# Chunk-state scan, injection and read-out regrouped to two pairs per step, with the scan and gather buffers laid out again

A Trainium2 kernel in raw Bass, reviewed for correctness before it was run.

## The reference

~~~python
import numpy as np
import jax
import jax.numpy as jnp
def _softmax(x, axis=-1):
    return jax.nn.softmax(x, axis=axis)
def _gelu(x):
    return jax.nn.gelu(x, approximate=True)
def _silu(x):
    return jax.nn.silu(x)
def _sigmoid(x):
    return jax.nn.sigmoid(x)
def _layernorm(x, axis=-1, eps=1e-05):
    m = jnp.mean(x, axis=axis, keepdims=True)
    v = jnp.var(x, axis=axis, keepdims=True)
    return (x - m) / jnp.sqrt(v + eps)
def _scatter_add(tgt, idx, src, axis=0):
    return tgt.at[idx].add(src)
def _segment_sum(src, seg, n):
    return jax.ops.segment_sum(src, seg, n)
kernel_name = 'mk_prb_d1_jaxref_r8_9cd6d6'
def setup_inputs(seed: int=0):
    np.random.seed(seed)
    _w = jnp.asarray
    def _L0_attn_setup():
        import jax, jax.numpy as jnp
        import numpy as np
        D_MODEL = 128
        HIDDEN = 256
        D_STATE = 16
        KERN = 3
        BATCH = 2
        SEQ = 256
        def _layernorm(x, g, b, eps=1e-05):
            m = jnp.mean(x, axis=-1, keepdims=True)
            v = jnp.var(x, axis=-1, keepdims=True)
            return (x - m) * jax.lax.rsqrt(v + eps) * g + b
        key = jax.random.key(seed)
        ks = jax.random.split(key, 10)
        w_scale = 0.02
        return {'x': jax.random.normal(ks[0], (BATCH, SEQ, D_MODEL), jnp.float32), 'W_x': jax.random.normal(ks[1], (HIDDEN, D_MODEL), jnp.float32) * w_scale, 'b_x': jnp.zeros((HIDDEN,), jnp.float32), 'W_g': jax.random.normal(ks[2], (HIDDEN, D_MODEL), jnp.float32) * w_scale, 'b_g': jnp.zeros((HIDDEN,), jnp.float32), 'conv_w': jax.random.normal(ks[3], (HIDDEN, 1, KERN), jnp.float32) * 0.3, 'conv_b': jnp.zeros((HIDDEN,), jnp.float32), 'A_raw': jax.random.normal(ks[4], (HIDDEN, D_STATE), jnp.float32), 'B_ssm': jax.random.normal(ks[5], (HIDDEN, D_STATE), jnp.float32), 'C_ssm': jax.random.normal(ks[6], (HIDDEN, D_STATE), jnp.float32), 'W_dt': jax.random.normal(ks[7], (HIDDEN, D_MODEL), jnp.float32) * w_scale, 'b_dt': jnp.zeros((HIDDEN,), jnp.float32), 'W_out': jax.random.normal(ks[8], (D_MODEL, HIDDEN), jnp.float32) * w_scale, 'b_out': jnp.zeros((D_MODEL,), jnp.float32), 'ln_g': jnp.ones((D_MODEL,), jnp.float32), 'ln_b': jnp.zeros((D_MODEL,), jnp.float32)}
    _L0_attn_in = _L0_attn_setup()
    def _L0_ffn_setup():
        import jax, jax.numpy as jnp
        import numpy as np
        HIDDEN = 128
        NUM_EXPERTS = 8
        TOP_K = 2
        B, S = (2, 256)
        key = jax.random.key(seed)
        k1, k2, k3, k4, k5 = jax.random.split(key, 5)
        d, dff, E = (HIDDEN, 4 * HIDDEN, NUM_EXPERTS)
        x = jax.random.normal(k1, (B, S, d), dtype=jnp.float32)
        W1 = jax.random.normal(k2, (E, d, dff), dtype=jnp.float32) * (1.0 / np.sqrt(d))
        b1 = jax.random.normal(k3, (E, dff), dtype=jnp.float32) * 0.01
        W2 = jax.random.normal(k4, (E, dff, d), dtype=jnp.float32) * (1.0 / np.sqrt(dff))
        b2 = jax.random.normal(k5, (E, d), dtype=jnp.float32) * 0.01
        return {'x': x, 'W1': W1, 'b1': b1, 'W2': W2, 'b2': b2}
    _L0_ffn_in = _L0_ffn_setup()
    _d = {'L0_attn_x': _L0_attn_in['x'], 'L0_attn_W_x': _L0_attn_in['W_x'], 'L0_attn_b_x': _L0_attn_in['b_x'], 'L0_attn_W_g': _L0_attn_in['W_g'], 'L0_attn_b_g': _L0_attn_in['b_g'], 'L0_attn_conv_w': _L0_attn_in['conv_w'], 'L0_attn_conv_b': _L0_attn_in['conv_b'], 'L0_attn_A_raw': _L0_attn_in['A_raw'], 'L0_attn_B_ssm': _L0_attn_in['B_ssm'], 'L0_attn_C_ssm': _L0_attn_in['C_ssm'], 'L0_attn_W_dt': _L0_attn_in['W_dt'], 'L0_attn_b_dt': _L0_attn_in['b_dt'], 'L0_attn_W_out': _L0_attn_in['W_out'], 'L0_attn_b_out': _L0_attn_in['b_out'], 'L0_attn_ln_g': _L0_attn_in['ln_g'], 'L0_attn_ln_b': _L0_attn_in['ln_b'], 'L0_ffn_W1': _L0_ffn_in['W1'], 'L0_ffn_b1': _L0_ffn_in['b1'], 'L0_ffn_W2': _L0_ffn_in['W2'], 'L0_ffn_b2': _L0_ffn_in['b2']}
    _x0 = _d['L0_attn_x']
    _d['L0_attn_x'] = jax.random.normal(jax.random.fold_in(jax.random.key(seed), 1), (32, 256, 128), dtype=_x0.dtype)
    del _x0
    return _d
def reference(L0_attn_x, L0_attn_W_x, L0_attn_b_x, L0_attn_W_g, L0_attn_b_g, L0_attn_conv_w, L0_attn_conv_b, L0_attn_A_raw, L0_attn_B_ssm, L0_attn_C_ssm, L0_attn_W_dt, L0_attn_b_dt, L0_attn_W_out, L0_attn_b_out, L0_attn_ln_g, L0_attn_ln_b, L0_ffn_W1, L0_ffn_b1, L0_ffn_W2, L0_ffn_b2):
    def _L0_attn_ref(x, W_x, b_x, W_g, b_g, conv_w, conv_b, A_raw, B_ssm, C_ssm, W_dt, b_dt, W_out, b_out, ln_g, ln_b):
        import jax, jax.numpy as jnp
        import numpy as np
        D_MODEL = 128
        HIDDEN = 256
        D_STATE = 16
        KERN = 3
        BATCH = 2
        SEQ = 256
        def _layernorm(x, g, b, eps=1e-05):
            m = jnp.mean(x, axis=-1, keepdims=True)
            v = jnp.var(x, axis=-1, keepdims=True)
            return (x - m) * jax.lax.rsqrt(v + eps) * g + b
        u = jnp.einsum('bld,hd->blh', x, W_x) + b_x
        g = jax.nn.sigmoid(jnp.einsum('bld,hd->blh', x, W_g) + b_g)
        pad = conv_w.shape[-1] // 2
        h = jax.lax.conv_general_dilated(jnp.transpose(u, (0, 2, 1)), conv_w, window_strides=(1,), padding=[(pad, pad)], feature_group_count=conv_w.shape[0], dimension_numbers=('NCH', 'OIH', 'NCH')) + conv_b[None, :, None]
        h = jnp.transpose(h, (0, 2, 1))
        u = u * g + h * (1.0 - g)
        dt = jax.nn.softplus(jnp.einsum('bld,hd->blh', x, W_dt) + b_dt).mean(axis=(0, 1))
        dt = jnp.clip(dt, 0.001, 2.0)
        A = -jax.nn.softplus(A_raw)
        A_d = jnp.exp(A * dt[:, None])
        B_d = (A_d - 1.0) / (A + 1e-06) * B_ssm
        Bsz, L, H = u.shape
        S = A_d.shape[1]
        def step(carry, u_t):
            new = A_d[None] * carry + B_d[None] * u_t[:, :, None]
            y_t = jnp.einsum('bhs,hs->bh', new, C_ssm)
            return (new, y_t)
        init = jnp.zeros((Bsz, H, S), dtype=u.dtype)
        _, ys = jax.lax.scan(step, init, jnp.transpose(u, (1, 0, 2)))
        y = jnp.transpose(ys, (1, 0, 2))
        out = jnp.einsum('blh,dh->bld', y, W_out) + b_out
        return _layernorm(x + out, ln_g, ln_b)
    def _L0_ffn_ref(x, W1, b1, W2, b2):
        import jax, jax.numpy as jnp
        import numpy as np
        HIDDEN = 128
        NUM_EXPERTS = 8
        TOP_K = 2
        B, S = (2, 256)
        Bm, Sm, d = x.shape
        E = W1.shape[0]
        x_flat = x.reshape(-1, d)
        h = jnp.mod(x_flat[:, :TOP_K].sum(axis=1).astype(jnp.int32), E)
        sel = jnp.stack([h, jnp.mod(h + 1, E)], axis=1)
        def step(acc, params):
            e, W1e, b1e, W2e, b2e = params
            w = jnp.any(sel == e, axis=1).astype(x.dtype) / TOP_K
            y = jnp.maximum(x_flat @ W1e + b1e, 0.0) @ W2e + b2e
            return (acc + w[:, None] * y, None)
        init = jnp.zeros_like(x_flat)
        out_flat, _ = jax.lax.scan(step, init, (jnp.arange(E), W1, b1, W2, b2))
        return out_flat.reshape(Bm, Sm, d)
    x = L0_attn_x
    xn = _layernorm(x, axis=-1)
    x = x + _L0_attn_ref(xn, L0_attn_W_x, L0_attn_b_x, L0_attn_W_g, L0_attn_b_g, L0_attn_conv_w, L0_attn_conv_b, L0_attn_A_raw, L0_attn_B_ssm, L0_attn_C_ssm, L0_attn_W_dt, L0_attn_b_dt, L0_attn_W_out, L0_attn_b_out, L0_attn_ln_g, L0_attn_ln_b) + _L0_ffn_ref(xn, L0_ffn_W1, L0_ffn_b1, L0_ffn_W2, L0_ffn_b2)
    return x
_drawn_inputs = setup_inputs
def setup_inputs(seed=0):
    import zlib
    import numpy as np
    out = dict(_drawn_inputs(seed))
    spreads = {'L0_attn_b_x': (0.0, 0.1),
     'L0_attn_b_g': (0.0, 0.8),
     'L0_attn_conv_b': (0.0, 0.1),
     'L0_attn_b_dt': (0.0, 2.0),
     'L0_attn_b_out': (0.0, 0.1),
     'L0_attn_ln_g': (1.0, 0.2),
     'L0_attn_ln_b': (0.0, 0.1)}
    factors = {'L0_attn_W_g': 5.976, 'L0_attn_W_dt': 64.0, 'L0_ffn_b1': 23.194, 'L0_ffn_b2': 8.0}
    for name, (base, spread) in spreads.items():
        noise = np.random.default_rng([zlib.crc32(name.encode()), seed]).standard_normal(out[name].shape)
        drawn = base * np.exp(spread * noise) if base else spread * noise
        out[name] = jnp.asarray(drawn.astype(out[name].dtype))
    for name, factor in factors.items():
        out[name] = (out[name] * factor).astype(out[name].dtype)
    return out
~~~

## The kernel before

This version passed the check below.

Parts that the change does not touch are left out, as marked.

~~~python
from contextlib import ExitStack
import concourse.bass as bass
from concourse import mybir
ALU = mybir.AluOpType
ACT = mybir.ActivationFunctionType
AX_X = mybir.AxisListType.X
F32 = mybir.dt.float32
F32R = mybir.dt.float32r
BF16 = mybir.dt.bfloat16
I32 = mybir.dt.int32
U32 = mybir.dt.uint32
P = 128
Q = 32
NQ = P // Q
FT = 256
EPS = 1e-5
SOFT = 20.0
DT_MIN, DT_MAX = 0.001, 2.0
def ssm_moe_layer(nc, x, W_x, b_x, W_g, b_g, conv_w, conv_b, A_raw, B_ssm, C_ssm, W_dt, b_dt,
                  W_out, b_out, ln_g, ln_b, W1, b1, W2, b2, out):
    B, L, D = x.shape
    H, S = A_raw.shape
    E, _, DFF = W1.shape
    assert D == P and H % P == 0 and DFF % P == 0 and L % P == 0
    NTOK = B * L
    NT = NTOK // P
    HB = H // P
    KB = DFF // P
    NC = L // Q
    BC = B * NC
    CH = 512
    NCH = NTOK // CH
    TPC = CH // P
    NG = P // NQ
    NPAIR = HB * NG // 2
    PPB = NG // 2
    MAXT = (NTOK + E * (FT - 1)) // FT
    ROWS = (MAXT + 2) * FT
    QT = 4
    TQ = NT // QT
    NACT = 11
    GB = 4
    NGATE = B // GB
    FH = FT // P
    NPM = 6
    AVF = 3
    NYP = 8
    with ExitStack() as ctx:
        def sb(name, shape, dt=F32):
            return ctx.enter_context(nc.sbuf_tensor(name, shape, dt))
        def sem(name):
            return ctx.enter_context(nc.semaphore(name))
        xs_dram = nc.dram_tensor("sorted_tokens", [ROWS, D], F32).ap()
        ys_dram = nc.dram_tensor("sorted_outputs", [ROWS, D], F32).ap()
        RA = sb("RA", [P, NTOK])
        RB = sb("RB", [P, HB, NTOK])
        RC = sb("RC", [P, HB, NTOK])
        XN = RA[:, :].rearrange("p (t d) -> p t d", d=D)
        UT = [RA[:, :].rearrange("p (g c) -> p g c", g=NG), RC[:, 0, :].rearrange("p (g c) -> p g c", g=NG)]
        YT = [RC[:, 1, :], RA[:, :]]
        INTRA = RB[:, 0, :].rearrange("p (g m) -> p g m", m=P)
        NGRP = HB * NG
        INJ = RB[:, 1, 0:NGRP * NQ * S].rearrange("p (g m) -> p g m", m=NQ * S)
        READ = RB[:, 1, NGRP * NQ * S:NGRP * NQ * S + NPAIR * P].rearrange("p (r m) -> p r m", m=P)
        RR = sb("RR", [P, 7 * CH], F32R)
        xh = [RR[:, s * CH:(s + 1) * CH] for s in range(2)]
        xl = [RR[:, (2 + s) * CH:(3 + s) * CH] for s in range(2)]
        PW = RR[:, 4 * CH:4 * CH + 2 * 3 * HB * P].rearrange("p (v j m) -> p v j m", v=2, m=P)
        W1h = [RR[:, o * DFF:(o + 1) * DFF] for o in (0, 1, 4)]
        W1l = [RR[:, o * DFF:(o + 1) * DFF] for o in (2, 3, 5)]
        XT = RR[:, 6 * DFF:6 * DFF + 2 * FT]
        XTF = sb("XTF", [P, FT])
        AR = sb("AR", [P, 11 * CH])
        xin = [AR[:, s * CH:(s + 1) * CH].rearrange("p (t d) -> p t d", d=D) for s in range(2)]
        mb = [AR[:, (2 + s) * CH:(3 + s) * CH] for s in range(2)]
        eb = [AR[:, (4 + s) * CH:(5 + s) * CH] for s in range(2)]
        junk = AR[:, 6 * CH:7 * CH]
        W2S = [AR[:, s * DFF:(s + 1) * DFF].rearrange("p (k d) -> p k d", k=KB) for s in range(3)]
        W1RAW = [AR[:, 3 * CH:4 * CH], AR[:, 9 * CH:10 * CH], AR[:, 10 * CH:11 * CH]]
        def raw_slot(k):
            return k + 1 if k < 2 else 0 if k == 2 else k % 3
        def raw_loads(k):
            return sum(raw_slot(j) == raw_slot(k) for j in range(k + 1))
        HID = [AR[:, (4 + 2 * n) * CH:(6 + 2 * n) * CH].rearrange("p (k t) -> p k t", k=KB) for n in range(2)]
        XSIN = AR[:, 8 * CH:8 * CH + FT].rearrange("p (h d) -> p h d", h=FH)
        YSB = AR[:, 8 * CH + FT:9 * CH].rearrange("p (h d) -> p h d", h=FH)
        TG = AR[:, 9 * CH:11 * CH]
        identity = sb("identity", [P, P])
        vrows = sb("vrows", [8 + E * KB, P])
        VC = sb("VC", [P, 8 + E * KB])
# ... lines 91 to 119 left out
        tsi = sb("tsi", [P, E + 1], I32)
        cmask = sb("cmask", [P, B * NC], BF16)
        A32 = sb("A32", [P, NPAIR])
        AP2 = sb("AP2", [P, 2, NPAIR])
        half4 = sb("half4", [P, 2, NQ])
        half = sb("half", [P, 2])
        jv = sb("jv", [P, Q + 1])
        jr = sb("jr", [P, Q])
        FST = [sb(f"FST{k}", [P, 8, 6]) for k in range(2)]
        fs = [[sb(f"fs{n}_{k}", [P, 8]) for n in range(5)] for k in range(3)]
        o = [0]
        def carve(region, n, dt=F32):
            a = region[:, o[0]:o[0] + n]
            o[0] += n
            return a if dt == F32 else a.bitcast(dt)
        RC1 = RC[:, 1, :]
        ZERO = carve(RC1, 10 * D)
        ST = carve(RC1, NT * 6).rearrange("p (t k) -> p t k", k=6)
        lt = [carve(RC1, NT) for _ in range(12)]
        ti = carve(RC1, NT, I32)
        OH = carve(RC1, E * NT // 2, BF16)
        PI = carve(RC1, E * NT)
        PA = carve(RC1, E * NT)
        ONE = carve(RC1, E * NT)
        ULT = carve(RC1, P // 2, BF16)
        ONEB = carve(RC1, P // 2, BF16)
        e9 = carve(RC1, E + 1)
        ts9 = carve(RC1, E + 1)
        e8 = [carve(RC1, E) for _ in range(5)]
        e8i = carve(RC1, E, I32)
        WRAW = carve(RC1, (3 * HB + HB) * D).rearrange("p (j d) -> p j d", d=D)
        NS2 = HB * S * (Q + 1)
        o[0] = 0
        EX = carve(RC1, NS2).rearrange("p (b s j) -> p b s j", b=HB, s=S)
        ER = carve(RC1, HB * S * Q).rearrange("p (b s j) -> p b s j", b=HB, s=S)
        KP = carve(RC1, HB * (2 * Q - 1)).rearrange("p (b j) -> p b j", b=HB)
        TA = carve(RC1, HB * (Q + 1) * Q)
        TB = carve(RC1, HB * (Q + 1) * Q)
        D0 = [AR[:, n * BC:(n + 1) * BC] for n in range(2)]
        SX = [AR[:, (2 + n) * BC:(3 + n) * BC] for n in range(2)]
        TB8 = 8
        NB8 = NT // TB8
        TC = TB8 * D
        def batch(region, k):
            return region[:, k * TC:(k + 1) * TC].rearrange("p (t d) -> p t d", d=D)
        NAR = NB8 // 2
        GA = [batch(AR[:, 2 * CH:], n) for n in range(NAR)] + [batch(RB[:, 0, 0:NTOK // 2], n) for n in range(NB8 - NAR)]
        TH = NTOK // 4
        VV = [batch(RB[:, 1, o4:], k) for o4 in (0, 2 * TH, TH, 3 * TH) for k in range(2)]
        assert NB8 == 8 and NG * P == NTOK // 2 and NG * NQ * S == NTOK // 4 and PPB * P == NTOK // 4
        PS = ctx.enter_context(nc.psum_tensor("PS", [P, 8, 512], F32))
        ps = [PS[:, n, :] for n in range(8)]
        lng_b = lng[:, :].rearrange("p (o d) -> p o d", o=1).broadcast_to([P, TB8, D])
        def vpsum(n, t):
            return ps[(2 * n + t // 4) % 8][:, (t % 4) * D:(t % 4 + 1) * D]
        s_x = [sem(f"x_loaded_{q}") for q in range(QT)]
        s_small = sem("small_loaded")
        s_wraw = sem("weights_loaded")
        s_const = sem("pool_constants")
        s_dve = sem("vector_chain")
        s_act = sem("scalar_chain")
        s_lnv = sem("variance_ready")
        s_lny = sem("rstd_estimate_ready")
        s_nmr = sem("scales_ready")
        s_nrm = sem("xn_quarter_ready_vector")
        s_nra = sem("xn_quarter_ready_scalar")
        s_wsh = sem("w1_high_ready")
        s_step = sem("pool_steps")
        s_step2 = sem("vector_steps")
        s_fg = sem("last_scaled")
        s_fp = sem("last_part_normalised_vector")
        s_actl = sem("last_log_ready")
        s_wt = sem("weights_transposed")
        s_wh = sem("weights_high_ready")
        s_wl = sem("weights_low_ready")
        s_vt = sem("vectors_transposed")
        s_vc = sem("vectors_ready")
        s_zero = sem("zero_tile_ready")
        s_fill = sem("sorted_tokens_cleared")
        s_oh = sem("one_hot_ready")
# ... lines 200 to 226 left out
        s_tt = sem("sorted_tile_transposed")
        s_xtr = sem("sorted_tile_in_place")
        s_xlo = sem("sorted_tile_low_ready")
        s_m1 = [sem(f"expert_{n}_hidden") for n in "ab"]
        s_re = [sem(f"expert_{n}_relu") for n in "ab"]
        s_m2 = sem("expert_output_summed")
        s_ysb = sem("expert_output_in_sbuf")
        s_yad = sem("expert_bias_added")
        s_yst = sem("expert_output_stored")
        s_inj = sem("injection_ready")
        s_d0 = sem("decay_row_ready")
        s_scan = sem("states_ready")
        s_yps = sem("pair_output_ready")
        s_yev = sem("pair_output_in_sbuf")
        s_ytr = sem("y_piece_transposed")
        s_gat = [sem(f"expert_outputs_gathered_{n}") for n in range(NB8)]
        s_xr = [sem(f"x_reloaded_{n}") for n in range(NB8)]
        s_po = sem("projection_out_ready")
        s_xa = sem("xn_again_ready")
# ... lines 246 to 258 left out
        ZR = 10
        XSR = ROWS // P
        NZ = -(-XSR // ZR)
        YR = (ROWS - NTOK) // P
# ... lines 263 to 273 left out
        NSMALL = len(small)
        def gate_cols(n):
            return slice(n * GB * L, (n + 1) * GB * L)
        def expert_bounds(eng):
            eng.wait_ge(s_bnd, 1)
            return [0] + [eng.value_load(tsi[0:1, e:e + 1], min_val=e, max_val=MAXT) for e in range(1, E + 1)]
        block = ctx.enter_context(nc.Block())
        @block.sync
        def _(sp):
            sp.sem_inc(s_yst, 16)
            for q in range(QT):
                sp.dma_start(XN[:, q * TQ:(q + 1) * TQ, :], x_v[:, q * TQ:(q + 1) * TQ, :]).then_inc(s_x[q], 16)
            for dst, src in small:
                sp.dma_start(dst, src, allow_slow_non_contiguous=True).then_inc(s_small, 16)
            sp.wait_ge(s_zero, 1)
            for n in range(NZ):
                w = min(ZR, XSR - n * ZR) * D
                sp.dma_start(xs_z[:, n * ZR * D:n * ZR * D + w], ZERO[:, 0:w]).then_inc(s_fill, 16)
            sp.dma_start(ys_dram[NTOK:ROWS, :].rearrange("(p r) d -> p (r d)", p=P)[:, 0:ZR * D], ZERO).then_inc(s_fill, 16)
            sp.dma_start(ys_dram[NTOK:ROWS, :].rearrange("(p r) d -> p (r d)", p=P)[:, ZR * D:], ZERO[:, 0:YR * D - ZR * D]
                         ).then_inc(s_fill, 16)
# ... lines 295 to 325 left out
            for g in range(E):
                if 1 <= g < E - 1:
                    sp.wait_ge(s_m2, bounds[g])
                    load_w2(g + 2)
                for k in w1_before.get(g, []):
# ... lines 331 to 340 left out
            for n in range(NB8):
                if n % (NB8 // 2) == 0:
                    sp.wait_ge(s_yps, PPB if n == 0 else NPAIR)
                sp.dma_start(VV[n], x_v[:, n * TB8:(n + 1) * TB8, :]).then_inc(s_xr[n], 16)
            for n in range(NB8):
# ... lines 346 to 349 left out
                sp.dma_start(out_v[:, n * TB8:(n + 1) * TB8, :], VV[n]).then_inc(s_out, 16)
            sp.wait_ge(s_out, 16 * NB8)
        @block.gpsimd
        def _(pool):
            nc.gpsimd.memset(ZERO, 0.0).then_inc(s_zero, 1)
            nc.gpsimd.iota(jv[:, :], [[1, Q + 1]], base=0, channel_multiplier=0,
                           allow_small_or_imprecise_dtypes=True).then_inc(s_jv, 1)
            nc.gpsimd.iota(jr[:, :], [[-1, Q]], base=Q - 1, channel_multiplier=0,
                           allow_small_or_imprecise_dtypes=True).then_inc(s_jv, 1)
            nc.gpsimd.memset(identity[:, :], 0.0).then_inc(s_const, 1)
            nc.gpsimd.memset(ULT, 1.0).then_inc(s_const, 1)
            nc.gpsimd.memset(cmask[:, :], 1.0).then_inc(s_const, 1)
            pool.wait_ge(s_const, 3)
            nc.gpsimd.affine_select(out=identity[:, :], in_=identity[:, :], compare_op=ALU.not_equal, fill=1.0, base=0,
# ... lines 364 to 366 left out
            nc.gpsimd.affine_select(out=cmask[:, :].rearrange("p (b c) -> p b c", c=NC),
                                    in_=cmask[:, :].rearrange("p (b c) -> p b c", c=NC), compare_op=ALU.is_gt,
                                    fill=0.0, base=0, pattern=[[0, B], [1, NC]], channel_multiplier=0).then_inc(s_const, 1)
            for q in range(QT):
                pool.wait_ge(s_nmr, q + 1)
# ... lines 372 to 379 left out
            for t in range(NT):
                nc.gpsimd.indirect_dma_start(out=xs_dram, out_offset=bass.IndirectOffsetOnAxis(ap=posi[:, t:t + 1], axis=0),
                                             in_=XN[:, t, :], in_offset=None).then_inc(s_scat, 16)
            def low_part(i):
                pool.wait_ge(s_xtr, i + 1)
                nc.gpsimd.tensor_tensor(XT[:, FT:2 * FT], XTF[:, :], XT[:, 0:FT].bitcast(F32), ALU.subtract
                                        ).then_inc(s_xlo, 1)
            bounds = expert_bounds(pool)
            low_part(0)
            for g in range(E):
                pool.wait_ge(s_w2[g % 3], 32 * (g // 3 + 1))
                pool.wait_ge(s_w2[(g + 1) % 3], 32 * ((g + 1) // 3 + 1))
                if g >= 1:
                    pool.wait_ge(s_yad, bounds[g])
                nc.gpsimd.tensor_tensor(b2p[:, :], b2s[:, g % 3, :], b2s[:, (g + 1) % 3, :], ALU.add).then_inc(s_b2, 1)
                pool.wait_ge(s_b2, 3 * g + 1)
# ... lines 396 to 400 left out
                with pool.Fori(bounds[g], bounds[g + 1]) as i:
                    low_part(i + 1)
                    pool.wait_ge(s_ysb, i + 2)
                    nc.gpsimd.tensor_tensor(YSB, YSB, b2p[:, :].rearrange("p (o d) -> p o d", o=1).broadcast_to([P, FH, D]),
                                            ALU.add).then_inc(s_yad, 1)
# ... lines 406 to 410 left out
            def base(n):
                pool.wait_ge(s_gat[n], 16 * TB8)
                pool.wait_ge(s_xr[n], 16)
                nc.gpsimd.tensor_tensor(GA[n], GA[n], VV[n], ALU.add).then_inc(s_base, 1)
            pool.wait_ge(s_yst, bounds[E] * 16 + 16)
            pool.wait_ge(s_m2, bounds[E])
            pool.wait_ge(s_xs, bounds[E] * 16 + 32)
            pool.sem_inc(s_step, 1)
            pool.wait_ge(s_mat, 1)
            for n in range(NAR):
                gather(n)
            pool.wait_ge(s_yps, PPB)
            for n in range(NAR, NB8):
                gather(n)
# ... lines 425 to 427 left out
            for n in range(NAR, NB8):
                base(n)
            pool.wait_ge(s_base, NB8)
            for n in range(NB8 - 1):
                if n < NPM:
# ... lines 433 to 436 left out
                pool.wait_ge(s_fg, n + 1)
                nc.gpsimd.tensor_tensor(VV[n], VV[n], GA[n], ALU.add).then_inc(s_fo, 1)
        @block.scalar
        def _(act):
# ... lines 441 to 517 left out
            act.wait_ge(s_pr[2][HB - 1], NCH)
            nc.scalar.activation(XT[:, 0:FT], ps[0][:, 0:FT], ACT.Copy).then_inc(s_xtr, 1)
            high_weights(1)
            gate_input(NCH - 1, True)
            softplus(NCH - 1, [1])
            nc.scalar.preload_act_table_set("sigmoid_and_others")
            NPIECE = HB * NGATE
            RCF = RC[:, :, :].rearrange("p b t -> p (b t)")
# ... lines 526 to 528 left out
            def place_tile(i):
                act.wait_ge(s_tt, i + 1)
                act.wait_ge(s_xlo, i)
                nc.scalar.activation(XTF[:, :], ps[4][:, 0:FT], ACT.Copy)
                nc.scalar.activation(XT[:, 0:FT], ps[4][:, 0:FT], ACT.Copy).then_inc(s_xtr, 1)
            for hb in range(HB):
                act.wait_ge(s_ge[hb], NCH)
                act.wait_ge(s_dte[hb], NCH)
                act.wait_ge(s_ln[hb], NCH)
            for g in range(E):
# ... lines 539 to 546 left out
                with act.Fori(bounds[g], bounds[g + 1]) as i:
# ... lines 548 to 560 left out
                    for h in range(FH):
                        ins = nc.scalar.activation(YSB[:, h, :], ps[5 + h][:, 0:D], ACT.Copy, scale=0.5)
                    ins.then_inc(s_ysb, 1)
            def again(n):
                act.wait_ge(s_base, n + 1)
# ... lines 566 to 570 left out
            AHEAD = 4
            for r in range(NPAIR):
                hb, rp = divmod(r, PPB)
                act.wait_ge(s_yps, r + 1)
                nc.scalar.activation(UT[hb][:, 2 * rp:2 * rp + 2, :],
                                     PS[:, 2 + 2 * (r % 3):4 + 2 * (r % 3), 0:BC], ACT.Copy).then_inc(s_yev, 1)
                if r in (NPAIR - 9, NPAIR - 6):
                    again((r - NPAIR + 9) // 3)
# ... lines 579 to 599 left out
        def _(dve):
# ... lines 601 to 605 left out
            V = nc.vector
# ... lines 607 to 626 left out
            def statistics(q):
# ... lines 628 to 632 left out
                variance(ST[:, c, :], mean[:, c], lt[3][:, c], lt[1][:, c], lt[2][:, c])
                V.tensor_scalar(lt[4][:, c], lt[1][:, c], EPS, None, ALU.add).then_inc(s_lnv, 1)
            def scales(q):
                c = slice(q * TQ, (q + 1) * TQ)
# ... lines 637 to 680 left out
            V.tensor_scalar(cbn[:, :], cb, -1.0, None, ALU.mult)
            V.tensor_scalar(sv[:, :, :], Araw[:, :, :], SOFT, None, ALU.min).then_inc(s_asp, 1)
            link(V.tensor_scalar(sv2[:, :, :], Araw[:, :, :], SOFT, None, ALU.subtract))
            link(V.tensor_scalar(sv2[:, :, :], sv2[:, :, :], 0.0, None, ALU.max))
            V.tensor_scalar(cwn[:, :, 1], cwn[:, :, 1], 1.0, None, ALU.add).then_inc(s_vc, 1)
            dve.wait_ge(s_rank, 2)
            link(V.tensor_tensor_scan(PI, ONE, ps[7], 0.0, ALU.mult, ALU.add))
# ... lines 688 to 716 left out
            def split_low(k):
                dve.wait_ge(s_wsh, k + 1)
                V.tensor_tensor(W1l[k % 3], W1RAW[raw_slot(k)], W1h[k % 3].bitcast(F32), ALU.subtract).then_inc(s_ws, 1)
            def step(s, i, last=False):
                c = i * 2 + s
                clamp(c, 0)
# ... lines 723 to 750 left out
            link(V.tensor_tensor(Aneg[:, :, :], sv[:, :, :], sv2[:, :, :], ALU.add))
            link(V.tensor_scalar(Aneg[:, :, :], Aneg[:, :, :], -1.0, None, ALU.mult))
            for hb in range(HB):
                link(V.tensor_scalar(aval[:, hb, :], Aneg[:, hb, :], dtv[:, hb, 0:1], None, ALU.mult))
            def split_weights(k):
                dve.wait_ge(s_w1[raw_slot(k)], 16 * raw_loads(k))
                if k >= 3:
                    dve.wait_ge(s_m2, bounds[k - 2])
                dve.sem_inc(s_step2, 1)
                V.tensor_copy(W1h[k % 3], W1RAW[raw_slot(k)]).then_inc(s_wsh, 1)
                split_low(k)
            dve.wait_ge(s_ws, 2)
            for hb in range(HB):
                for n in range(NGATE):
                    c = gate_cols(n)
                    u, z = RB[:, hb, c], RC[:, hb, c]
                    u3 = u.rearrange("p (b l) -> p b l", l=L)
                    t3 = TG.rearrange("p (b l) -> p b l", l=L)
# ... lines 769 to 776 left out
                    if hb == 0 and n == 0:
                        dve.wait_ge(s_scat, 16 * NT)
                        dve.wait_ge(s_xin[0], 16 * NCH // 2)
                        dve.wait_ge(s_xin[1], 16 * NCH // 2)
                    w = GB * NC
                    link(V.transpose(UT[hb][:, :, n * w:(n + 1) * w].rearrange("p g c -> p c g"),
                                     z.rearrange("p (c i) -> p c i", i=Q)))
                    if hb == 0 and n == 0:
# ... lines 785 to 792 left out
            ins.then_inc(s_earg, 1)
            V.memset(INTRA.rearrange("p g m -> p (g m)"), 0.0)
            V.memset(INJ.rearrange("p g m -> p (g m)"), 0.0)
            V.memset(KP.rearrange("p b j -> p (b j)"), 0.0)
            V.memset(READ.rearrange("p g m -> p (g m)"), 0.0)
            dve.wait_ge(s_const, 6)
            link(V.tensor_copy(bop[:, :], bo[:, :]))
# ... lines 800 to 808 left out
            dve.wait_ge(s_eexp, 1)
            V.tensor_scalar(sv[:, :, :], EX[:, :, :, 1], -1.0, None, ALU.add)
            link(V.tensor_scalar(sv2[:, :, :], Aneg[:, :, :], 1e-6, None, ALU.add))
            link(V.reciprocal(sv2[:, :, :], sv2[:, :, :]))
            link(V.tensor_tensor(sv[:, :, :], sv[:, :, :], sv2[:, :, :], ALU.mult))
            link(V.tensor_tensor(sv[:, :, :], sv[:, :, :], Bssm[:, :, :], ALU.mult))
            link(V.tensor_tensor(sv2[:, :, :], sv[:, :, :], Cssm[:, :, :], ALU.mult))
            KT = TA[:, 0:HB * Q * S].rearrange("p (b j s) -> p b j s", b=HB, s=S)
# ... lines 817 to 823 left out
            TO = TA[:, 0:HB * Q * Q].rearrange("p (b i j) -> p b i j", b=HB, j=Q)
            TT = TB[:, 0:HB * Q * Q].rearrange("p (b g i) -> p b g i", b=HB, i=Q)
# ... lines 826 to 828 left out
            link(V.transpose(TB[:, 0:HB * Q * Q].rearrange("p (b g i) -> p b i g", b=HB, i=Q), TO))
            IN5 = RB[:, 0, :].rearrange("p (b g q i) -> p b g q i", b=HB, q=NQ, i=Q)
            for q in range(NQ):
                r = slice(Q * q, Q * q + Q)
                for hb in range(HB):
                    ins = V.tensor_copy(IN5[r, hb, :, q, :], TT[r, hb])
            link(ins)
            IE = TA[:, 0:HB * S * Q].rearrange("p (b s j) -> p b s j", b=HB, s=S)
            IT = TB[:, 0:HB * S * Q].rearrange("p (b g s) -> p b g s", b=HB, s=S)
            for hb in range(HB):
                ins = V.tensor_tensor(IE[:, hb], ER[:, hb],
                                      sv[:, hb, :].rearrange("p (s o) -> p s o", o=1).broadcast_to([P, S, Q]), ALU.mult)
            link(ins)
            link(V.transpose(TB[:, 0:HB * S * Q].rearrange("p (b g s) -> p b s g", b=HB, s=S), IE))
            INJ5 = INJ.rearrange("p (b g) (q s) -> p b g q s", b=HB, q=NQ)
            for q in range(NQ):
                r = slice(Q * q, Q * q + Q)
                for hb in range(HB):
                    ins = V.tensor_copy(INJ5[r, hb, :, q, :], IT[r, hb])
            link(ins)
            RD = TA.rearrange("p (b i x) -> p b i x", b=HB, x=Q)
            for hb in range(HB):
                for rep in range(Q // S):
                    V.tensor_tensor(RD[:, hb, 0:Q, rep * S:(rep + 1) * S],
                                    EX[:, hb, :, 1:Q + 1].rearrange("p s j -> p j s"),
                                    Cssm[:, hb, :].rearrange("p (o s) -> p o s", o=1).broadcast_to([P, Q, S]), ALU.mult)
                    ins = V.tensor_copy(RD[:, hb, Q, rep * S:(rep + 1) * S], EX[:, hb, :, Q])
            link(ins)
            for hb in range(HB):
                ins = V.transpose(TB.rearrange("p (b g i) -> p b i g", b=HB, i=Q + 1)[:, hb],
                                  RD[:, hb])
            link(ins)
            RT = TB.rearrange("p (r a i) -> p a r i", a=2, i=Q + 1)
            for ab in range(2):
                for q in range(NQ):
                    src = slice(Q * q, Q * (q + 1))
                    dst = slice(Q * (2 * ab + q // 2), Q * (2 * ab + q // 2 + 1))
                    V.tensor_scalar(READ[dst, :, q * Q:(q + 1) * Q], RT[src, ab, :, 0:Q], half[src, q % 2:q % 2 + 1], None,
                                    ALU.mult)
                    ins = V.tensor_scalar(AP2[dst, q % 2, :], RT[src, ab, :, Q], half[src, q % 2:q % 2 + 1], None, ALU.mult)
            link(ins)
            link(V.tensor_tensor(A32[:, :], AP2[:, 0, :], AP2[:, 1, :], ALU.add))
            dve.wait_ge(s_re[0], bounds[E] * KB)
            for n in range(2):
                ins = V.memset(ps[n][:, 0:BC].rearrange("p (b c) -> p b c", c=NC)[:, :, 0], 0.0)
            ins.then_inc(s_mat, 1)
            def y_piece(hb, n):
                if n == 0:
                    dve.wait_ge(s_yev, (hb + 1) * PPB)
                w = BC // NYP
                V.transpose(YT[hb][:, n * w * Q:(n + 1) * w * Q].rearrange("p (c i) -> p c i", i=Q),
                            UT[hb][:, :, n * w:(n + 1) * w].rearrange("p g c -> p c g")).then_inc(s_ytr, 1)
            dve.wait_ge(s_m2, bounds[E])
            for r in range(NPAIR):
                if r >= 2:
                    dve.wait_ge(s_yps, r - 1)
                V.tensor_scalar(D0[r % 2], cmask[:, :], A32[:, r:r + 1], None, ALU.mult).then_inc(s_d0, 1)
                dve.wait_ge(s_d0, r + 1)
                dve.wait_ge(s_inj, r + 1)
                V.tensor_tensor_scan(SX[r % 2], D0[r % 2], ps[r % 2][:, 0:BC], 0.0, ALU.mult, ALU.add).then_inc(s_scan, 1)
                if 1 <= r - PPB <= NYP:
                    y_piece(0, r - PPB - 1)
            for n in range(2):
                y_piece(1, n)
            def sums(n):
                st, f = FST[n % 2], fs[n % 3]
                for t in range(TB8):
                    if t % 4 == 0:
                        dve.wait_ge(s_po, 2 * n + t // 4 + 1)
                    ins = V.bn_stats(st[:, t, :], vpsum(n, t))
                link(ins)
                if n >= 3:
                    dve.wait_ge(s_fn, n - 2)
                variance(st[:, :, :], f[0][:, :], f[1][:, :], f[2][:, :], f[4][:, :])
                V.tensor_scalar(f[1][:, :], f[2][:, :], EPS, None, ALU.add).then_inc(s_fv, 1)
            def finish(n):
                vv = VV[n]
                if n < NPM:
                    return
                dve.wait_ge(s_fn, n + 1)
                dve.wait_ge(s_fg, n)
                if n >= AVF:
                    dve.wait_ge(s_fp, n - AVF + 1)
                V.tensor_tensor(vv, vv, lng_b, ALU.mult).then_inc(s_fg, 1)
                if n == NB8 - 1:
                    dve.wait_ge(s_fg, n + 1)
                    dve.wait_ge(s_base, NB8)
                    V.tensor_tensor(vv, vv, GA[n], ALU.add).then_inc(s_flast, 1)
            sums(0)
            for n in range(NB8):
                f = fs[n % 3]
                dve.wait_ge(s_fy, n + 1)
                refine(f[1][:, :], f[3][:, :], f[2][:, :], f[4][:, :])
                V.scalar_tensor_tensor(f[4][:, :], f[0][:, :], -1.0, f[3][:, :], ALU.mult, ALU.mult).then_inc(s_fr, 1)
                dve.wait_ge(s_fr, n + 1)
# ... lines 924 to 926 left out
                if n >= AVF:
                    ins.then_inc(s_fp, 1)
                for k in range(2 * n + 2, min(2 * n + 4, NYP)):
                    y_piece(1, k)
                if n + 1 < NB8:
                    sums(n + 1)
                if n >= 1:
                    finish(n - 1)
            finish(NB8 - 1)
        @block.tensor
        def _(pe):
            T = nc.tensor
# ... lines 939 to 943 left out
            R = 8 + E * KB
            T.transpose(ps[2][:, 0:R], vrows[:, :], identity[0:R, 0:R]).then_inc(s_vt, 1)
            pe.wait_ge(s_oh, 1)
            T.matmul(ps[6], ULT, OH, start=True, stop=True).then_inc(s_rank, 1)
            T.matmul(ps[7], ONEB, OH, start=True, stop=True).then_inc(s_rank, 1)
            def transpose_tile(i, bank):
                pe.wait_ge(s_xs, i * 16 + 16)
# ... lines 951 to 960 left out
            def project(s, i, parts=range(3)):
                c = i * 2 + s
                pe.wait_ge(s_lo[s], i + 1)
                for j in parts:
                    free = (s_dte, s_ue, s_ge)[j]
                    for hb in range(HB):
                        if not isinstance(c, int) or c:
                            pe.wait_ge(free[hb], c)
                        n, bank = j * HB + hb, ps[2 + 2 * j + hb]
                        T.matmul(bank, PW[:, 0, n, :], xh[s], start=True, stop=False)
                        T.matmul(bank, PW[:, 0, n, :], xl[s], start=False, stop=False)
                        T.matmul(bank, PW[:, 1, n, :], xh[s], start=False, stop=True).then_inc(s_pr[j][hb], 1)
            pe.wait_ge(s_wl, 2)
            transpose_chunk(0, 0)
# ... lines 975 to 978 left out
            project(0, 0, [2])
            bounds = expert_bounds(pe)
            transpose_chunk(0, 1)
            project(1, 0)
# ... lines 983 to 994 left out
            for g in range(E):
                if g == 0:
                    pe.wait_ge(s_ws, 1)
                    pe.wait_ge(s_w2[0], 32)
                with pe.Fori(bounds[g], bounds[g + 1]) as i:
                    pe.wait_ge(s_xlo, i + 1)
                    for n in range(2):
                        slot = (g + n) % 3
                        if n == 1:
                            pe.wait_ge(s_ws, g + 2)
                        for k in range(KB):
                            bank = ps[2 * n + k // 2][:, (k % 2) * FT:(k % 2 + 1) * FT]
                            w = slice(k * P, (k + 1) * P)
                            T.matmul(bank, W1h[slot][:, w], XT[:, 0:FT], start=True, stop=False)
                            T.matmul(bank, W1h[slot][:, w], XT[:, FT:2 * FT], start=False, stop=False)
                            T.matmul(bank, W1l[slot][:, w], XT[:, 0:FT], start=False, stop=True).then_inc(s_m1[n], 1)
                    if g == 0:
                        pe.wait_ge(s_ue[0], NCH)
                    transpose_tile(i + 1, 4)
                    if g == 0:
                        pe.wait_ge(s_ue[1], NCH)
                        pe.wait_ge(s_ge[0], NCH)
                    pe.wait_ge(s_ysb, i + 1)
                    for n in range(2):
                        slot = (g + n) % 3
                        if n == 1:
                            pe.wait_ge(s_w2[slot], 32 * ((g + 1) // 3 + 1))
                        for k in range(KB):
                            pe.wait_ge(s_re[n], i * KB + (k + 1))
                            for h in range(FH):
                                ins = T.matmul(ps[5 + h][:, 0:D], HID[n][:, k, h * P:(h + 1) * P], W2S[slot][:, k, :],
                                               start=(n == 0 and k == 0), stop=(n == 1 and k == KB - 1))
                    ins.then_inc(s_m2, 1)
            pe.wait_ge(s_mat, 1)
            def inject(r):
                hb, rp = divmod(r, PPB)
                if r >= 2:
                    pe.wait_ge(s_scan, r - 1)
                for ab in range(2):
                    g = 2 * rp + ab
                    u = UT[hb][:, g, :].rearrange("p (b c) -> p b c", c=NC)[:, :, 0:NC - 1]
                    dst = ps[r % 2][64 * ab:64 * ab + 64, 0:BC].rearrange("p (b c) -> p b c", c=NC)[:, :, 1:NC]
                    ins = T.matmul(dst, INJ[:, hb * NG + g, :], u, start=True, stop=True)
                ins.then_inc(s_inj, 1)
            inject(0)
            for r in range(NPAIR):
                hb, rp = divmod(r, PPB)
                if r >= 3:
                    pe.wait_ge(s_yev, r - 2)
                if r + 1 < NPAIR:
                    inject(r + 1)
                if r == 1:
                    pe.wait_ge(s_xtr, bounds[E] + 1)
                    pe.wait_ge(s_ysb, bounds[E] + 1)
                banks = [ps[2 + 2 * (r % 3) + ab][:, 0:BC] for ab in range(2)]
                for ab in range(2):
                    g = 2 * rp + ab
                    T.matmul(banks[ab], INTRA[:, hb * NG + g, :], UT[hb][:, g, :], start=True, stop=False)
                pe.wait_ge(s_scan, r + 1)
                for ab in range(2):
                    rows = slice(64 * ab, 64 * ab + 64)
                    ins = T.matmul(banks[ab], READ[rows, r, :], SX[r % 2][rows, :], start=False, stop=True)
                ins.then_inc(s_yps, 1)
            pe.wait_ge(s_yev, NPAIR)
            for n in range(NT // 4):
                pe.wait_ge(s_ytr, NYP + n * NYP // (NT // 4) + 1)
                pe.wait_ge(s_xa, n // 2 + 1)
                if n >= 8:
                    pe.wait_ge(s_fn, n // 2 - 3)
                    if n // 2 - 4 >= AVF:
                        pe.wait_ge(s_fp, n // 2 - 3 - AVF)
                for t in range(4):
                    tt = 4 * n + t
                    dst = ps[n % 8][:, t * D:(t + 1) * D]
                    T.matmul(dst, first[:, :], bop[:, :], start=True, stop=False)
                    for hb in range(HB):
                        T.matmul(dst, YT[hb][:, tt * P:(tt + 1) * P], WoT[:, hb, :], start=False, stop=False)
                    ins = T.matmul(dst, identity[:, :], VV[n // 2][:, tt % TB8, :], start=False, stop=True)
                ins.then_inc(s_po, 1)
_INS = ['x', 'W_x', 'b_x', 'W_g', 'b_g', 'conv_w', 'conv_b', 'A_raw', 'B_ssm', 'C_ssm', 'W_dt', 'b_dt', 'W_out', 'b_out',
        'ln_g', 'ln_b']
_INS = ['L0_attn_' + n for n in _INS] + ['L0_ffn_' + n for n in ('W1', 'b1', 'W2', 'b2')]
_OUTS = [((32, 256, 128), 'float32')]
def kernel(**inputs):
    import numpy as _np
    import concourse.bacc as _bacc
    from concourse import mybir as _mybir
    from concourse.bass_utils import run_bass_kernel_spmd as _run
    nc = _bacc.Bacc("TRN2", target_bir_lowering=False, num_devices=1, dynamic_dma_scratch_size=8192)
    arrays, args = {}, []
    for name in _INS:
        a = _np.ascontiguousarray(inputs[name])
        arrays[f"in_{name}_dram"] = a
        args.append(nc.dram_tensor(f"in_{name}_dram", a.shape, _mybir.dt.from_np(a.dtype), kind="ExternalInput").ap())
    for i, (shape, dtype) in enumerate(_OUTS):
        dt = _mybir.dt.from_np(_np.dtype(dtype))
        args.append(nc.dram_tensor(f"out_{i}_dram", shape, dt, kind="ExternalOutput").ap())
    ssm_moe_layer(nc, *args)
    r = _run(nc, [arrays], core_ids=[0])
    got = tuple(r.results[0][f"out_{i}_dram"] for i in range(len(_OUTS)))
    return got[0]
~~~

## The change

The recurrence over chunk states ran once per pair: 32 scans of 256 columns, each with its own decay row, injection and handshake. The change handles two pairs ("a duo") per step, so a scan covers a full 512-column PSUM bank and there are 16 scans. The zero in `cmask` at each sequence's first chunk restarts the state where the second pair begins. `D0` becomes one 512-wide row, `SX` two 512-wide buffers, and `GA` moves up by one `CH` to make room.

~~~diff
--- before.py
+++ after.py
@@ -154,17 +154,19 @@
         ER = carve(RC1, HB * S * Q).rearrange("p (b s j) -> p b s j", b=HB, s=S)
         KP = carve(RC1, HB * (2 * Q - 1)).rearrange("p (b j) -> p b j", b=HB)
         TA = carve(RC1, HB * (Q + 1) * Q)
         TB = carve(RC1, HB * (Q + 1) * Q)
-        D0 = [AR[:, n * BC:(n + 1) * BC] for n in range(2)]
-        SX = [AR[:, (2 + n) * BC:(3 + n) * BC] for n in range(2)]
+        D0 = AR[:, 0:2 * BC]
+        SX = [AR[:, 2 * (n + 1) * BC:2 * (n + 2) * BC] for n in range(2)]
+        NDUO = NPAIR // 2
+        DPB = PPB // 2
         TB8 = 8
         NB8 = NT // TB8
         TC = TB8 * D
         def batch(region, k):
             return region[:, k * TC:(k + 1) * TC].rearrange("p (t d) -> p t d", d=D)
         NAR = NB8 // 2
-        GA = [batch(AR[:, 2 * CH:], n) for n in range(NAR)] + [batch(RB[:, 0, 0:NTOK // 2], n) for n in range(NB8 - NAR)]
+        GA = [batch(AR[:, 3 * CH:], n) for n in range(NAR)] + [batch(RB[:, 0, 0:NTOK // 2], n) for n in range(NB8 - NAR)]
         TH = NTOK // 4
         VV = [batch(RB[:, 1, o4:], k) for o4 in (0, 2 * TH, TH, 3 * TH) for k in range(2)]
         assert NB8 == 8 and NG * P == NTOK // 2 and NG * NQ * S == NTOK // 4 and PPB * P == NTOK // 4
         PS = ctx.enter_context(nc.psum_tensor("PS", [P, 8, 512], F32))
@@ -869,26 +871,31 @@
             link(ins)
             link(V.tensor_tensor(A32[:, :], AP2[:, 0, :], AP2[:, 1, :], ALU.add))
             dve.wait_ge(s_re[0], bounds[E] * KB)
             for n in range(2):
-                ins = V.memset(ps[n][:, 0:BC].rearrange("p (b c) -> p b c", c=NC)[:, :, 0], 0.0)
+                ins = V.memset(ps[n][:, :].rearrange("p (b c) -> p b c", c=NC)[:, :, 0], 0.0)
             ins.then_inc(s_mat, 1)
             def y_piece(hb, n):
                 if n == 0:
                     dve.wait_ge(s_yev, (hb + 1) * PPB)
                 w = BC // NYP
                 V.transpose(YT[hb][:, n * w * Q:(n + 1) * w * Q].rearrange("p (c i) -> p c i", i=Q),
                             UT[hb][:, :, n * w:(n + 1) * w].rearrange("p g c -> p c g")).then_inc(s_ytr, 1)
             dve.wait_ge(s_m2, bounds[E])
-            for r in range(NPAIR):
-                if r >= 2:
-                    dve.wait_ge(s_yps, r - 1)
-                V.tensor_scalar(D0[r % 2], cmask[:, :], A32[:, r:r + 1], None, ALU.mult).then_inc(s_d0, 1)
-                dve.wait_ge(s_d0, r + 1)
-                dve.wait_ge(s_inj, r + 1)
-                V.tensor_tensor_scan(SX[r % 2], D0[r % 2], ps[r % 2][:, 0:BC], 0.0, ALU.mult, ALU.add).then_inc(s_scan, 1)
-                if 1 <= r - PPB <= NYP:
-                    y_piece(0, r - PPB - 1)
+            for q in range(NDUO):
+                if q >= 1:
+                    dve.wait_ge(s_scan, q)
+                for k in range(2):
+                    r = 2 * q + k
+                    V.tensor_scalar(D0[:, k * BC:(k + 1) * BC], cmask[:, :], A32[:, r:r + 1], None, ALU.mult
+                                    ).then_inc(s_d0, 1)
+                if q >= 2:
+                    dve.wait_ge(s_yps, 2 * q - 2)
+                dve.wait_ge(s_d0, 2 * q + 2)
+                dve.wait_ge(s_inj, q + 1)
+                V.tensor_tensor_scan(SX[q % 2], D0, ps[q % 2], 0.0, ALU.mult, ALU.add).then_inc(s_scan, 1)
+                if q >= DPB:
+                    y_piece(0, q - DPB)
             for n in range(2):
                 y_piece(1, n)
             def sums(n):
                 st, f = FST[n % 2], fs[n % 3]
@@ -1025,37 +1032,45 @@
                                 ins = T.matmul(ps[5 + h][:, 0:D], HID[n][:, k, h * P:(h + 1) * P], W2S[slot][:, k, :],
                                                start=(n == 0 and k == 0), stop=(n == 1 and k == KB - 1))
                     ins.then_inc(s_m2, 1)
             pe.wait_ge(s_mat, 1)
-            def inject(r):
-                hb, rp = divmod(r, PPB)
-                if r >= 2:
-                    pe.wait_ge(s_scan, r - 1)
-                for ab in range(2):
-                    g = 2 * rp + ab
-                    u = UT[hb][:, g, :].rearrange("p (b c) -> p b c", c=NC)[:, :, 0:NC - 1]
-                    dst = ps[r % 2][64 * ab:64 * ab + 64, 0:BC].rearrange("p (b c) -> p b c", c=NC)[:, :, 1:NC]
-                    ins = T.matmul(dst, INJ[:, hb * NG + g, :], u, start=True, stop=True)
+            def inject(q):
+                hb, dp = divmod(q, DPB)
+                if q >= 2:
+                    pe.wait_ge(s_scan, q - 1)
+                for k in range(2):
+                    for ab in range(2):
+                        g = 4 * dp + 2 * k + ab
+                        u = UT[hb][:, g, :].rearrange("p (b c) -> p b c", c=NC)[:, :, 0:NC - 1]
+                        dst = ps[q % 2][64 * ab:64 * ab + 64, k * BC:(k + 1) * BC].rearrange(
+                            "p (b c) -> p b c", c=NC)[:, :, 1:NC]
+                        ins = T.matmul(dst, INJ[:, hb * NG + g, :], u, start=True, stop=True)
                 ins.then_inc(s_inj, 1)
+            def out_bank(r, ab):
+                return ps[2 + 2 * (r % 3) + ab][:, 0:BC]
             inject(0)
-            for r in range(NPAIR):
-                hb, rp = divmod(r, PPB)
-                if r >= 3:
-                    pe.wait_ge(s_yev, r - 2)
-                if r + 1 < NPAIR:
-                    inject(r + 1)
-                if r == 1:
-                    pe.wait_ge(s_xtr, bounds[E] + 1)
-                    pe.wait_ge(s_ysb, bounds[E] + 1)
-                banks = [ps[2 + 2 * (r % 3) + ab][:, 0:BC] for ab in range(2)]
-                for ab in range(2):
-                    g = 2 * rp + ab
-                    T.matmul(banks[ab], INTRA[:, hb * NG + g, :], UT[hb][:, g, :], start=True, stop=False)
-                pe.wait_ge(s_scan, r + 1)
-                for ab in range(2):
-                    rows = slice(64 * ab, 64 * ab + 64)
-                    ins = T.matmul(banks[ab], READ[rows, r, :], SX[r % 2][rows, :], start=False, stop=True)
-                ins.then_inc(s_yps, 1)
+            for q in range(NDUO):
+                hb, dp = divmod(q, DPB)
+                if q + 1 < NDUO:
+                    inject(q + 1)
+                for k in range(2):
+                    r = 2 * q + k
+                    if r >= 3:
+                        pe.wait_ge(s_yev, r - 2)
+                    if r == 1:
+                        pe.wait_ge(s_xtr, bounds[E] + 1)
+                        pe.wait_ge(s_ysb, bounds[E] + 1)
+                    for ab in range(2):
+                        g = 4 * dp + 2 * k + ab
+                        T.matmul(out_bank(r, ab), INTRA[:, hb * NG + g, :], UT[hb][:, g, :], start=True, stop=False)
+                pe.wait_ge(s_scan, q + 1)
+                for k in range(2):
+                    r = 2 * q + k
+                    for ab in range(2):
+                        rows = slice(64 * ab, 64 * ab + 64)
+                        ins = T.matmul(out_bank(r, ab), READ[rows, r, :], SX[q % 2][rows, k * BC:(k + 1) * BC],
+                                       start=False, stop=True)
+                    ins.then_inc(s_yps, 1)
             pe.wait_ge(s_yev, NPAIR)
             for n in range(NT // 4):
                 pe.wait_ge(s_ytr, NYP + n * NYP // (NT // 4) + 1)
                 pe.wait_ge(s_xa, n // 2 + 1)
~~~

## The check

The check is the build for the chip, then a run in the instruction-level simulator with its race detector on. The run must end, and the outputs must be finite and agree with the reference within bounds. The ways it can end:

A. it passes
B. a data race: two accesses to the same memory (SBUF, PSUM or DRAM) that nothing orders, a PSUM bank conflict among them
C. a semaphore race: a wait that different increments can meet, or an increment or clear that is not ordered with a wait and can change what the wait sees
D. deadlock or hang: instructions wait on each other for ever, whether the build finds the cycle, the simulator stops, or the run times out
E. NaN or inf turns up in an output or on the way
F. wrong values: finite, but they differ from the reference by more than the check allows
G. a read of memory that was never written or still holds another tile's data, or an access out of bounds
H. the build refuses the kernel: no space, an operand or instruction that the hardware rules do not allow, or a check of the builder such as low-precision accumulation
I. the chip stops the program with an error

## The review, before the run

Sizes: BC=256, NC=8, NPAIR=32, PPB=16, NDUO=16, DPB=8, NYP=8, CH=512.

**AR layout.** `D0` is 0:512, `SX` is 512:1536 and `GA[0..3]` is 1536:5632, which is exactly the end of AR (11*512).
- `SX[1]` now lies on `W2S[2]`. The DVE passes `dve.wait_ge(s_m2, bounds[E])` first. The last expert's matmuls wait for `s_w2[2]` at 96, so load 8 has landed and been read.
- `GA[3]` now also covers `W1RAW[2]`, whose last reader is `split_low(8)`. That reaches Pool through `s_ws` at 9, then PE, then `s_m2`. Expert 7 has tokens, so its loop runs. Safe.

**Scan banks.** The memset now zeroes column 0 of every 8-column block across all of `ps[0]` and `ps[1]`. It follows `s_re[0] >= bounds[E]*KB`, so both halves have been drained. The second `start=True` in a bank clears only written-bits, not data, as the Trainium skill's PSUM page states. `inject(q)` waits for `s_scan >= q-1`, so scan q-2 has left the bank.

**Indices.** g = 4dp+2k+ab equals 2rp+ab with rp = 2dp+k. `A32` and `READ` use r = 2q+k. At column 256 the decay and the injected value are both 0, so no state crosses between pairs.

**Counts.**
- `s_d0` reaches 2q+2 and `s_inj` reaches q+1, matching their waits.
- `SX[q%2]` was last read by pair 2q-3, and `s_yps >= 2q-2` covers it.
- The single `D0` is guarded by `dve.wait_ge(s_scan, q)`.
- `s_yps` still counts 32, so the SP and Pool waits at PPB and NPAIR keep their meaning.

**Deadlock.** The `s_yev` waits in duo q ask for pairs 2q-3 and 2q-2, both published by duo q-1. The waits at r==1 now precede pair 0's read-out, but they depend only on the finished expert phase. `y_piece(0,0)` after scan 8 needs pair 15, which needs scan 7. No cycle is visible.

**Output banks.** Two pairs are open at once in different banks out of three sets, and each set is evicted before reuse.

**Least trusted: the end of the DVE loop.** Formerly `1 <= r - PPB <= NYP` put `y_piece(0, 7)` at r=24. Seven more scans followed. The wait for `s_yev >= 32` in `y_piece(1, 0)` was therefore reached through a later scan, PE and ACT, which ordered that transpose.

Now `if q >= DPB: y_piece(0, q - DPB)` puts it at q=15, after the last scan. The next DVE instruction is `y_piece(1, 0)`.
- `y_piece(0,7)` reads `UT[0][:, :, 224:256]`, which is RA columns 224:256 of every 256-column group.
- `y_piece(1,0)` writes `YT[1][:, 0:1024]`, which is RA 0:1024 and so groups 0 to 3. `y_piece(1,1)` writes RA 1024:2048. Both overlap those reads.
- The only wait between them is `s_yev >= 32`. That descends from scan 15, issued before `y_piece(0,7)`. The DVE never waits for `s_ytr`, which that transpose increments.

Only program order on one engine separates the read from the overwrite. Elsewhere the kernel does not rely on that. `D0` was double-buffered although only the DVE touches it, and the single `D0` now gets a wait on the DVE's own scan. Pool waits for its own `s_yad` before rewriting `b2p`. If the detector wants completion ordered by a semaphore for a read followed by a write on one engine, this pair is reported. If it accepts program order there, the values come out right.

**Numerics.** The arithmetic per column is unchanged.

Chances: A 0.36, B 0.54, C 0.02, D 0.03, E 0.01, F 0.02, G 0.01, H 0.01, I 0.00.
Forecast: B.

## The result

The version failed with a data race.

~~~text
RaceCondition: Single-core race (core 0)
WRITE(RA) without proper synchronization with prior op READ(RA) which is DVE instruction #578, but this WRITE is only synchronized with DVE instructions through #577.
Prior Instruction I-3166 : DVE StreamTranspose out=[dt.float32@RC_set+15360:[[16384, 128], [1, 1024]]] in=[dt.float32@RA_set+224:[[8192, 128], [1, 32], [256, 32]]]  update:S[y_piece_transposed]++1
Current Instruction I-3168 : DVE StreamTranspose wait:S[pair_output_in_sbuf]>=32 out=[dt.float32@RA_set:[[8192, 128], [1, 1024]]] in=[dt.float32@RC_set:[[16384, 128], [1, 32], [256, 32]]]  update:S[y_piece_transposed]++1
~~~

## The repair

A later version passed the same check. Against the failing version:

~~~diff
--- before.py
+++ after.py
@@ -889,18 +889,19 @@
                     V.tensor_scalar(D0[:, k * BC:(k + 1) * BC], cmask[:, :], A32[:, r:r + 1], None, ALU.mult
                                     ).then_inc(s_d0, 1)
                 if q >= 2:
                     dve.wait_ge(s_yps, 2 * q - 2)
                 dve.wait_ge(s_d0, 2 * q + 2)
                 dve.wait_ge(s_inj, q + 1)
                 V.tensor_tensor_scan(SX[q % 2], D0, ps[q % 2], 0.0, ALU.mult, ALU.add).then_inc(s_scan, 1)
                 if q >= DPB:
                     y_piece(0, q - DPB)
+            dve.wait_ge(s_ytr, NYP)
             for n in range(2):
                 y_piece(1, n)
             def sums(n):
                 st, f = FST[n % 2], fs[n % 3]
                 for t in range(TB8):
                     if t % 4 == 0:
                         dve.wait_ge(s_po, 2 * n + t // 4 + 1)
                     ins = V.bn_stats(st[:, t, :], vpsum(n, t))
                 link(ins)
~~~

## Why

The fault is a read followed by a write of the same columns of `RA` by two DVE transposes, with no wait that covers the read.

**The two instructions.** With BC=256 and NYP=8, `w` is 32.
- `y_piece(0, 7)` writes `YT[0]` at 7·1024, which is `RC_set` offset 8192+7168=15360. It reads `UT[0][:, :, 224:256]`, which is `RA` from offset 224, 32 columns in each 256-column group. That is the tool's prior instruction exactly.
- `y_piece(1, 0)` writes `YT[1][:, 0:1024]`, and `YT[1]` is `RA`. It reads `UT[1]` at `RC_set` offset 0 and waits for `pair_output_in_sbuf` at 32. That is the tool's current instruction.
- The write over 0:1024 overlaps the read at 224:256, 480:512, 736:768 and 992:1024.

**Why no wait covers it.** The new loop places the piece by `if q >= DPB: y_piece(0, q - DPB)`. With NDUO=16 and DPB=8, piece 7 falls at q=15, after the last scan. The next DVE instruction that touches data is `y_piece(1, 0)`.

Its only wait is `dve.wait_ge(s_yev, (hb + 1) * PPB)`, that is 32. Going backwards, that eviction needs `s_yps` at 32, and the PE's read-out for it needs `pe.wait_ge(s_scan, q + 1)` at 16, the scan of q=15. So the wait proves that scan finished and nothing the DVE issued later. In code order that scan stands directly before `y_piece(0, 7)`, which fits "synchronized with DVE instructions through #577" against a read at #578.

**Why the earlier version passed.** `if 1 <= r - PPB <= NYP` placed piece 7 at r=24, with the scans of r=25 to 31 after it. The same wait then descended from the scan of r=31. The tool counts DVE order as a prefix ("through #577"), so a later scan that is waited for covers every earlier transpose. The change removed that tail of scans.

**The repair.** One line is added: `dve.wait_ge(s_ytr, NYP)` before the two `y_piece(1, n)` calls. In the code shown, `y_piece` is what increments `s_ytr`. The eight `y_piece(0, ·)` calls precede the wait and every `y_piece(1, ·)` follows it, so the value 8 can be met only when all eight have completed.

This is a true ordering of the read before the write, not a way of hiding it from the checker. It also covers `y_piece(1, 1)`, which writes `RA` 1024:2048 and overlaps the same read in groups 4 to 7, and the later pieces. It cannot deadlock: the eight increments come from earlier instructions of the same queue.

**What is unrelated.** The repair leaves the new layout of `D0`, `SX` and `GA`, the wider memset, and the PE's `inject` and read-out loops as the change left them, and the later version passed. An alternative, putting the pieces one duo earlier so that a scan follows the last, is not run: piece 0 would need pair 15's eviction before the scan of q=8 is issued.

The evidence does not show whether any value would have come out wrong. What is shown of the run is the race, and for the regrouped loop only the repaired version is shown to agree with the reference.

## On a chip

Not settled, and no harm is shown. The Trainium skill's PSUM page calls VectorE's queue strict FIFO, and its VectorE page measures stale data for a same-engine read after a write. This is a write after a read, a case that page does not measure, and the write must also wait for `s_yev`. A wrong result on a chip therefore looks unlikely, but nothing shown guarantees that the earlier transpose has finished reading.

## The review in hindsight

The review named the fault, the two instructions, the overlapping columns and the letter. The deciding step was to ask where the last piece lands after regrouping: "Formerly `1 <= r - PPB <= NYP` put `y_piece(0, 7)` at r=24", against q=15 in the new loop. It then followed the one remaining wait back to its origin: "That descends from scan 15, issued before `y_piece(0,7)`".

What it left open was whether the detector accepts program order on one engine, and this kept A at 0.36. Its best evidence was in the diff itself: `dve.wait_ge(s_scan, q)` guards the single `D0`, which only the DVE reads and writes, against exactly such a write after a read. The review cited that wait. The race report confirms the reading, since it counts the write as synchronized with DVE instructions only through #577, although #578 comes before the write in program order. One slip is harmless: the review has pairs 2q-3 and 2q-2 both published by duo q-1, but pair 2q-3 belongs to duo q-2, which is earlier still.

## What to carry to other kernels

When a loop is regrouped into fewer, larger trips, find where each side job that rides on the loop lands, above all on the last trip. An instruction may have been ordered only because later instructions of its engine were waited for through other engines, and shortening that tail removes the order silently. For each buffer that is reused, trace the wait before the overwrite back to the instruction it proves complete, and check that it stands, on the reader's own compute engine, at or after the last reader. Readers on other engines need their own trace, and a DMA whose source a compute engine overwrites needs one to its completion, since DMAs issued in order need not finish in order. In this report, program order on the Vector engine did not count.
